# A change to a kernel

A Trainium2 kernel in raw Bass. Each change is traced through the code before it is run; then its result is given, and at the end why.

## The inputs

From the reference program:

~~~python
kernel_name = 'mk_sandwich_d2_jaxref_r4_773f9b'
~~~

The reference program's inputs, by name, type and shape:

~~~text
L0_attn_hidden_states: float32 [4, 512, 512]
L0_attn_in_proj_w: float32 [1024, 512]
L0_attn_gate_proj_w: float32 [1024, 512]
L0_attn_out_proj_w: float32 [512, 1024]
L0_attn_conv_weight: float32 [1024, 4]
L0_attn_conv_bias: float32 [1024]
L0_attn_dt_w: float32 [16, 64]
L0_attn_dt_b: float32 [16]
L0_attn_A_log: float32 [16, 64]
L0_attn_B: float32 [16, 64]
L0_attn_C: float32 [16, 64]
L0_attn_D: float32 [16, 64]
L0_ffn_gate_weight: float32 [8, 512]
L0_ffn_gate_up_weights: float32 [8, 704, 512]
L0_ffn_down_weights: float32 [8, 512, 352]
L0_ffn_shared_gate_up: float32 [1408, 512]
L0_ffn_shared_down: float32 [512, 704]
L1_attn_Wq: float32 [512, 2048]
L1_attn_Wk: float32 [512, 2048]
L1_attn_Wv: float32 [512, 2048]
L1_attn_Wa: float32 [512, 16]
L1_attn_ba: float32 [16]
L1_attn_Wb: float32 [512, 16]
L1_attn_bb: float32 [16]
L1_attn_Wg: float32 [512, 2048]
L1_attn_Wo: float32 [2048, 512]
L1_attn_qcw: float32 [2048, 4]
L1_attn_qcb: float32 [2048]
L1_attn_kcw: float32 [2048, 4]
L1_attn_kcb: float32 [2048]
L1_attn_vcw: float32 [2048, 4]
L1_attn_vcb: float32 [2048]
L1_attn_ln_w: float32 [128]
L1_attn_ln_b: float32 [128]
L1_ffn_switch_w: float32 [8, 262144]
L1_ffn_switch_b: float32 [8]
L1_ffn_w1: float32 [8, 32, 32]
L1_ffn_b1: float32 [8, 32]
L1_ffn_w2: float32 [8, 32, 32]
L1_ffn_b2: float32 [8, 32]
L1_ffn_w3: float32 [512, 512]
L1_ffn_b3: float32 [512]
~~~

## The kernel

This version passes the check below. Parts that the changes do not touch are left out, as marked.

~~~python
from contextlib import ExitStack
import concourse.bass as bass
from concourse import mybir
from concourse.alu_op_type import AluOpType as ALU
ACT = mybir.ActivationFunctionType
AX = mybir.AxisListType
F32 = mybir.dt.float32
U32 = mybir.dt.uint32
I32 = mybir.dt.int32
P = 128
DM = 512
KD = DM // P
NB = 4
SEQ = 512
TPB = SEQ // P
# ... lines 16 to 19 left out
TAPS = 4
# ... lines 21 to 26 left out
NH = 16
DH = 128
HG = 4
# ... lines 30 to 126 left out
def norm_y_scalar(e, n, r, eps):
    e.wait_ge(n.y_mv, TPB * r + TPB)
    e.activation(n.ln1[:, :], n.mv1[:, :, 1], ACT.Ln, bias=eps).then_inc(n.y_ln, 1)
    e.wait_ge(n.y_ln, r + 1)
    e.activation(n.rs1[:, :], n.ln1[:, :], ACT.Exp, scale=-0.5).then_inc(n.y_rstd, 1)
def norm_x_scalar(e, n, r, eps):
    e.wait_ge(n.x_mv, TPB * r + TPB)
    e.activation(n.ln2[:, :], n.mv2[:, :, 1], ACT.Ln, bias=eps).then_inc(n.x_ln, 1)
    e.wait_ge(n.x_ln, r + 1)
    e.activation(n.rs2[:, :], n.ln2[:, :], ACT.Exp, scale=-0.5).then_inc(n.x_rstd, 1)
# ... lines 137 to 174 left out
def phase_ssm(pr, con, XT):
# ... lines 176 to 178 left out
    T1 = TAPS - 1
    RS = 15
    with ExitStack() as st:
# ... lines 182 to 186 left out
        conv_w, conv_b = sb("conv_w", [P, CT, TAPS]), sb("conv_b", [P, CT])
# ... lines 188 to 192 left out
        conv = sb("conv", [P, 2, SEQ])
        xc, th = sb("xc", [P, CT, SEQ]), sb("th", [P, 2, CT, SEQ])
        soft = sb("soft", [P, 2, SEQ])
        pos = sb("pos", [P, 2, SEQ])
        dt = sb("dt", [P, 2, SEQ])
        decay = sb("decay", [P, 2, SEQ])
        drive = sb("drive", [P, 2, SEQ])
        skip = sb("skip", [P, 2, SEQ])
        state = sb("state", [P, 2, SEQ])
# ... lines 202 to 205 left out
        pj = [ps(f"pj{i}", [P, SEQ]) for i in range(2)]
        gt = ps("gt", [P, SEQ])
        dtp = [ps(f"dtp{i}", [P, SEQ]) for i in range(2)]
# ... lines 209 to 216 left out
        conv_step = sem("conv_step")
# ... lines 218 to 283 left out
        def _(e):
# ... lines 285 to 293 left out
            def project(m):
                b, c = m // CT, m % CT
                if m >= 2:
                    e.wait_ge(conv_step, (m - 1) * T1)
                for k in range(KD):
                    mm = e.matmul(pj[c % 2][:, :], w_in[:, k, c * P:(c + 1) * P], XT[:, b, k, :],
# ... lines 300 to 326 left out
            for h in range(NH2):
# ... lines 328 to 342 left out
                elif h + 1 < NB:
# ... lines 344 to 359 left out
        def _(e):
# ... lines 361 to 367 left out
            def first(m):
# ... lines 369 to 372 left out
                e.activation(conv[:, c % 2, :], pj[c % 2][:, :], ACT.Identity, bias=conv_b[:, c:c + 1],
                             scale=conv_w[:, c, TAPS - 1:TAPS]).then_inc(tap_done, 1)
# ... lines 375 to 377 left out
                e.activation(th[:, b % 2, c, :], gt[:, :], ACT.Tanh, scale=0.5).then_inc(gt_free, 1)
            def silu(m):
                c = m % CT
                e.wait_ge(conv_step, (m + 1) * T1)
# ... lines 382 to 384 left out
                e.activation(xc[:, c, :], conv[:, c % 2, :], ACT.Silu).then_inc(silu_done, 1)
            def step_size(m):
# ... lines 387 to 391 left out
                e.activation(s, z, ACT.Abs, bias=dt_b[:, c:c + 1]).then_inc(soft_step, 1)
                e.activation(pos[:, c % 2, :], z, ACT.Relu, bias=dt_b[:, c:c + 1]).then_inc(pos_done, 1)
                e.wait_ge(soft_step, 3 * m + 1)
                e.activation(s, s, ACT.Exp, scale=-1.0).then_inc(soft_step, 1)
                e.wait_ge(soft_step, 3 * m + 2)
                e.activation(s, s, ACT.Ln, bias=1.0).then_inc(soft_step, 1)
            def decays(m):
# ... lines 399 to 402 left out
                e.activation(decay[:, c % 2, :], dt[:, c % 2, :], ACT.Exp, scale=neg_a[:, c:c + 1]).then_inc(decay_done, 1)
            def take_y(b, t):
# ... lines 405 to 407 left out
                e.activation(y[:, t, :], yo[t % 2][:, :], ACT.Copy, scale=0.5).then_inc(y_free, 1)
# ... lines 409 to 446 left out
        def _(e):
# ... lines 448 to 491 left out
            def taps(m):
                c = m % CT
                e.wait_ge(tap_done, m + 1)
                for s in range(1, TAPS):
                    if s > 1:
                        e.wait_ge(conv_step, m * T1 + s - 1)
                    o = conv[:, c % 2, s:SEQ]
                    e.scalar_tensor_tensor(o, pj[c % 2][:, 0:SEQ - s], conv_w[:, c, TAPS - 1 - s:TAPS - s], o,
                                           ALU.mult, ALU.add).then_inc(conv_step, 1)
# ... lines 501 to 530 left out
            for h in range(NH2):
# ... lines 532 to 537 left out
                elif h < NB - 1:
# ... lines 539 to 611 left out
def phase_moe_shared(pr, con, XT, w_gu, gu_loaded, rt):
    nc, io = pr.nc, pr.io
    NF = NSH * len(FT)
    with ExitStack() as st:
# ... lines 616 to 622 left out
        hs = [sb(f"hs{i}", [P, SEQ]) for i in range(2)]
        act = sb("act", [P, NF, SEQ])
# ... lines 625 to 637 left out
        g_ps = [ps(f"g{i}", [P, SEQ]) for i in range(2)]
        u_ps = [ps(f"u{i}", [P, SEQ]) for i in range(2)]
        y_ps = [ps(f"y{i}", [P, DM]) for i in range(TPB)]
        as_tiles = lambda bank: bank[:, 0:NT * NE].rearrange("p (t e) -> p t e", e=NE)
        logits, earlier, in_tile = as_tiles(y_ps[0]), as_tiles(y_ps[1]), as_tiles(y_ps[2])
# ... lines 643 to 713 left out
            for dst, mask in ((earlier, "before"), (in_tile, "ones")):
# ... lines 715 to 821 left out
def phase_moe_experts(pr, con, w_gu, gu_loaded, rt):
    nc, io = pr.nc, pr.io
    NF = len(FT)
    with ExitStack() as st:
# ... lines 826 to 834 left out
        g_ps, u_ps = two(ps, "g", [P, SEQ]), two(ps, "u", [P, SEQ])
# ... lines 836 to 1030 left out
def phase_gates(pr, con, XT, tab):
    nc, io = pr.nc, pr.io
    with ExitStack() as st:
        sb = lambda n, s: pr.sb(st, "g_" + n, s)
        sem = lambda n: pr.sem("g_" + n)
        w_ab, bias = sb("w_ab", [P, KD, 2 * NH]), sb("bias", [P, 2 * NH])
# ... lines 1037 to 1046 left out
        def _(e):
            e.dma_start(w_ab[:, :, :], io["w_ab"]).then_inc(loaded, 16)
            e.dma_start(bias[:, :], io["b_ab"].partition_broadcast(P)).then_inc(loaded, 16)
# ... lines 1050 to 1063 left out
        def _(e):
# ... lines 1065 to 1070 left out
            e.activation(soft[:, :, :], soft[:, :, :], ACT.Exp, scale=-1.0).then_inc(soft_step, 1)
            e.wait_ge(soft_step, 2)
            e.activation(soft[:, :, :], soft[:, :, :], ACT.Ln, bias=1.0).then_inc(soft_step, 1)
# ... lines 1074 to 1077 left out
        def _(e):
            e.wait_ge(z_ready, 1)
            e.wait_ge(loaded, 32)
            e.tensor_tensor(z[:, :, :], z_ps[:, :, :], bias[:, :].unsqueeze(1).to_broadcast([P, NT, 2 * NH]), ALU.add).then_inc(z_done, 1)
# ... lines 1082 to 1090 left out
def phase_delta(pr, con, tab):
    nc, io = pr.nc, pr.io
    HC = HG * DH
    H4 = [P, HG, P]
    NR = NG * NB
    TAP_STEPS = TAPS - 1
    KEY_SCALE = DH ** -0.5
    CONVS = 3 * HG
# ... lines 1099 to 1105 left out
    with ExitStack() as st:
# ... lines 1107 to 1110 left out
        conv_t = [sb(f"conv_t{i}", [P, 3, HG, TAPS + 1]) for i in range(2)]
        ln_w, ln_b = sb("ln_w", [P, DH]), sb("ln_b", [P, DH])
        xs = [sb(f"xs{i}", [P, KD, SEQ]) for i in range(2)]
        heads = [{m: sb(f"{m}T{i}", [P, HG, SEQ]) for m in "kq"} for i in range(2)]
        values = sb("vT", [P, HG, SEQ])
        for pair in heads:
            pair["v"] = values
        gates = [sb(f"gate{i}", [P, TPB, HG, DH]) for i in range(2)]
        conv = sb("conv", [P, 4, SEQ])
        beta, log_decay, before, upto, whole = (sb(k, [P, TPB, HG]) for k in ("beta", "log_decay", "before", "upto", "whole"))
        masked_la, masked_b = sb("masked_la", [P, HG, P]), sb("masked_b", [P, HG, P])
        G = sb("G", [P, 2, HG, P])
        negL = sb("negL", [P, TPB, HG, P])
        A = sb("A", [P, TPB, HG, P])
        R, T = sb("R", [P, TPB, HG, P]), sb("T", [P, TPB, HG, P])
        Z = sb("Z", [P, TPB, HG, P])
        kd = sb("kd", [P, TPB - 1, HG, DH])
        negv = sb("negv", [P, TPB, HG, DH])
        S = sb("S", [P, HG, DH])
        err = sb("err", [P, HG, DH])
        o = sb("o", [P, TPB, HG, DH])
        oT = sb("oT", [P, HG, P])
        o_st, o_mv = sb("o_st", [P, NM, 6]), sb("o_mv", [P, NM, 2])
        o_ve, o_t, o_rs, o_nb = sb("o_ve", [P, NM]), sb("o_t", [P, NM]), sb("o_rs", [P, NM]), sb("o_nb", [P, NM])
        corners = err[:, :, :].rearrange("p h m -> p (h m)").rearrange("p (c h j) -> p c h j", c=TPB, h=HG)
        block_L = sb("block_L", [P, BB, BB])
        block_X = sb("block_X", [P, BB, BH])
        block_t = sb("block_t", [P, BB * BB // 7])
        block_one = sb("block_one", [P, BB, BH])
        flat_L = block_L[:, :, :].rearrange("p j i -> p (j i)")
        corner_T, corner_R = (flat_L[:, i * NM * BB:(i + 1) * NM * BB].rearrange("p (c h m) -> p c h m", c=TPB, h=HG) for i in range(2))
        one_of = [flat_L[:, i * BB * BH:(i + 1) * BB * BH].rearrange("p (j k) -> p j k", k=BH) for i in range(2)]
        upper_of, upper, lower = sb("upper_of", [P, TPB]), sb("upper", [P, 1]), sb("lower", [P, 1])
        pj = [ps(f"pj{i}", [P, SEQ]) for i in range(2)]
        kk_ps, kq_ps, d_ps, z_ps, r_ps, t_ps = (ps(k, [P, SEQ]) for k in ("kk", "kq", "d", "z", "r", "t"))
        by_head = lambda bank: bank[:, :].rearrange("p (h m) -> p h m", h=HG)
        kk, kq, d4, z4, r4, t4 = (by_head(x) for x in (kk_ps, kq_ps, d_ps, z_ps, r_ps, t_ps))
        p4 = [by_head(x) for x in pj]
        by_block = lambda bank: bank[:, :].rearrange("p (c h t) -> p c h t", c=TPB, h=HG)
        by_pair = lambda bank: bank[:, :].rearrange("p (c h t) -> p c h t", c=2, h=HG)
        z_block, r_block = [by_block(z_ps), by_block(d_ps)], [by_block(r_ps), by_block(kk_ps)]
        z_pair, r_pair, t_pair = [by_pair(z_ps), by_pair(d_ps)], [by_pair(r_ps), by_pair(kk_ps)], [by_pair(t_ps), by_pair(d_ps)]
        even_of = [slice(2 * BB * b, 2 * BB * b + BB) for b in range(2)]
# ... lines 1154 to 1160 stand in the diff
        w_ready = {m: sem(f"w_{m}_ready") for m in "kgqv"}
        ln_loaded = sem("ln_loaded")
        xs_loaded = [sem(f"xs_loaded{i}") for i in range(2)]
        ct_loaded = [sem(f"ct_loaded{i}") for i in range(2)]
        masks_made, cleared, halves_made = sem("masks_made"), sem("cleared"), sem("halves_made")
        tables = sem("tables")
        pj_ready, gp_ready = sem("pj_ready"), sem("gp_ready")
        tap_done = sem("tap_done")
        conv_step = sem("conv_step")
        silu_done = sem("silu_done")
        g_copied, g_done = sem("g_copied"), sem("g_done")
        la_masked, b_masked = sem("la_masked"), sem("b_masked")
        d_ready, decay_done, G_done = sem("d_ready"), sem("decay_done"), sem("G_done")
        kk_ready, L_done, A_done = sem("kk_ready"), sem("L_done"), sem("A_done")
        corner_cut = sem("corner_cut")
        sub_step = sem("sub_step")
        T_turned, R_turned = sem("T_turned"), sem("R_turned")
        T_done, R_done = sem("T_done"), sem("R_done")
        kt_ready, kd_done, vt_ready, v_done = sem("kt_ready"), sem("kd_done"), sem("vt_ready"), sem("v_done")
        zl_ready, zl_done = sem("zl_ready"), sem("zl_done")
        rl_ready, rl_done, rb_done = sem("rl_ready"), sem("rl_done"), sem("rb_done")
        tl_ready, tl_done = sem("tl_ready"), sem("tl_done")
        kS_ready, v_less = sem("kS_ready"), sem("v_less")
        qS_ready, qS_done = sem("qS_ready"), sem("qS_done")
        err_ready, err_done = sem("err_ready"), sem("err_done")
        dS_ready, S_done = sem("dS_ready"), sem("S_done")
        Ae_ready, o_done = sem("Ae_ready"), sem("o_done")
        o_stats, o_mean, o_rstd = sem("o_stats"), sem("o_mean"), sem("o_rstd")
        o_normed = sem("o_normed")
        o_gated = sem("o_gated")
        ot_ready = sem("ot_ready")
# ... lines 1192 to 1203 left out
        def _(e):
# ... lines 1205 to 1211 left out
            def load_round(q):
                e.dma_start(xs[q % 2][:, :, :], io["xt_d"][q % NB]).then_inc(xs_loaded[q % 2], 16)
                e.dma_start(conv_t[q % 2][:, :, :, :], io["conv_t"][q // NB]).then_inc(ct_loaded[q % 2], 16)
# ... lines 1215 to 1221 left out
            for r in range(NR):
                hg = r // NB
                before_next = r % NB == NB - 2 and hg + 1 < NG
                if before_next:
                    e.wait_ge(pj_ready, CONVS * (r + 1) + HG)
                    load_w("k", hg + 1)
                    w_here("k", hg + 1)
                if r + 2 < NR:
                    e.wait_ge(gp_ready, TPB * r + TPB)
                    e.wait_ge(conv_step, TAP_STEPS * (CONVS * (r + 1) + 2))
# ... lines 1232 to 1235 left out
                if before_next:
                    for i, m in ((1, "q"), (2, "v")):
                        e.wait_ge(pj_ready, CONVS * (r + 1) + HG * (i + 1))
# ... lines 1239 to 1241 left out
        def _(e):
            for s, k in ((conv_step, 2 * TAP_STEPS), (silu_done, 4), (ot_done, 2), (ot_stored, 16)):
# ... lines 1244 to 1281 left out
            def finish_gates(r, buf):
                for c in range(TPB):
                    e.wait_ge(g_copied, r * TPB + c + 1)
                    stand(e, pr.waits_passed)
                    e.tensor_scalar(gates[buf][:, c], gates[buf][:, c], 0.5, 0.5, ALU.mult, ALU.add).then_inc(g_done, 1)
            def gate_out(q, buf, c):
# ... lines 1288 to 1291 left out
                for i, (b, op) in enumerate(((over_heads(ln_w), ALU.mult), (over_heads(ln_b), ALU.add), (gates[buf][:, c], ALU.mult))):
# ... lines 1293 to 1295 left out
                    e.tensor_tensor(o[:, c], o[:, c], b, op).then_inc(o_gated, 1)
            def a_round(r, buf, last=False):
                for c in range(1, TPB):
                    mask_gates(r, c)
                finish_gates(r, buf)
                if after_first(r):
                    e.wait_ge(T_turned, r + 1)
                    stand(e, pr.waits_passed)
                    for c in range(TPB):
                        gate_out(r - 1, 1 - buf, c)
                if not last:
                    e.wait_ge(qS_done, (r + 1) * (TPB - 1))
                    stand(e, pr.waits_passed)
                    copy_tables(r + 1)
                    mask_gates(r + 1, 0)
            def first():
                copy_tables(0)
                mask_gates(0, 0)
            def tail(r, buf):
                a_round(r, buf, last=True)
                for c in range(TPB):
                    gate_out(r, buf, c)
            rounds(e, first, lambda r, buf, half: a_round(r, buf), tail)
        @block.tensor
        def _(e):
            def unit(q, xb, u, halves_=(0, 1), xs_at=None, gates_before=True):
                for half in halves_:
                    if half == 0:
                        if u == 0:
                            e.wait_ge(xs_loaded[xb], xs_at)
                        if u % HG == 0:
# ... lines 1327 to 1335 stand in the diff
                                      start=(k == 0), stop=(k == KD - 1))
                mm.then_inc(pj_ready, 1) if halves_[-1] == 1 else None
            def gate_piece(r, xb, i, last):
                if i == 0:
                    e.wait_ge(w_ready["g"], r + 1)
                if i < 2:
                    e.wait_ge(conv_step, TAP_STEPS * (CONVS * (r + 1) + (2 - i if last else 4 + i)))
                else:
                    e.wait_ge(g_copied, TPB * r + i - 1)
                for k in range(KD):
                    mm = e.matmul(pj[1 - i % 2][:, :], xs[xb][:, k, i * P:(i + 1) * P], w["g"][:, k, :], start=(k == 0), stop=(k == KD - 1))
                mm.then_inc(gp_ready, 1)
            def turn_out(q, c):
                n = q * TPB + c
                e.wait_ge(o_gated, 3 * n + 3)
                e.wait_ge(ot_done, n + 2)
                for h in range(HG):
                    mm = e.transpose(d4[:, h, :], o[:, c, h, :], con["ident"][:, :])
                mm.then_inc(ot_ready, 1)
            def a_round(r, buf, half, last=False):
                qT, kT, vT = (heads[buf][m] for m in "qkv")
                chunk = lambda a, h, c: a[:, h, c * P:(c + 1) * P]
                def next_unit(u, halves_=(0, 1)):
                    if not last:
                        unit(r + 1, 1 - buf, u, halves_, 16 * half + 16)
                e.wait_ge(silu_done, CONVS * r + 2 * HG + 4)
                for c in range(TPB):
                    n = r * TPB + c
                    if c > 0:
                        e.wait_ge(A_done, n)
                    elif after_first(r):
                        e.wait_ge(o_done, n)
                    for h in range(HG):
                        e.matmul(kk[:, h, :], chunk(kT, h, c), chunk(kT, h, c), start=True, stop=True)
                        mm = e.matmul(kq[:, h, :], chunk(kT, h, c), chunk(qT, h, c), start=True, stop=True)
                    mm.then_inc(kk_ready, 1)
                    e.wait_ge(la_masked, n + 1)
                    if c > 0:
                        e.wait_ge(decay_done, n)
                    elif after_first(r):
                        e.wait_ge(ot_done, (r - 1) * TPB + 2)
                    e.matmul(d4, con["after"][:, :], masked_la[:, :, :], start=True, stop=True).then_inc(d_ready, 1)
                    if c == TPB - 1:
                        gate_piece(r, buf, 0, last)
                    if c < TPB - 1:
# ... lines 1381 to 1385 left out
                        next_unit(c)
                gate_piece(r, buf, 1, last)
                e.wait_ge(silu_done, CONVS * r + CONVS + 4)
                for c in range(TPB):
# ... lines 1390 to 1397 left out
                    elif c == 2:
                        next_unit(HG - 1)
# ... lines 1400 to 1408 left out
                def r_blocks():
                    e.wait_ge(A_done, r * TPB + TPB)
# ... lines 1411 to 1413 left out
                    stand(e, pr.waits_passed)
                    for c in range(TPB):
                        for h in range(HG):
                            for b, (up, down) in enumerate(zip(even_of, odd_of)):
                                mm = e.matmul(r_block[b][up, c, h, :], Z[down, c, h, up], R[down, c, h, down], start=True, stop=True)
                                if c == TPB - 1 and h == HG - 1:
                                    mm.then_inc(rl_ready, 1)
                def turn_inverse(p):
                    if p == 0:
                        e.wait_ge(v_done, r * TPB + TPB)
                        e.wait_ge(R_done, TPB * r + TPB)
                        e.wait_ge(rl_done, 3 * r + 1)
                        e.wait_ge(rb_done, r + 1)
                        stand(e, pr.waits_passed)
                    for c in (2 * p, 2 * p + 1):
                        for h in range(HG):
                            mm = e.transpose(t_pair[p][:, c % 2, h, :], R[upper_half, c, h, :], con["ident"][upper_half, upper_half])
                    mm.then_inc(tl_ready, 1)
                def z_half(p):
                    e.wait_ge(tl_done, PAIRS * r + p + 1)
                    stand(e, pr.waits_passed)
                    for c in (2 * p, 2 * p + 1):
                        for h in range(HG):
                            mm = e.matmul(z_pair[p][lower_half, c % 2, h, :], negL[upper_half, c, h, lower_half],
                                          T[upper_half, c, h, upper_half], start=True, stop=True)
                    mm.then_inc(zl_ready, 1)
                def r_half(p):
                    e.wait_ge(zl_done, 4 * r + 3 + p)
                    stand(e, pr.waits_passed)
                    for c in (2 * p, 2 * p + 1):
                        for h in range(HG):
# ... lines 1445 to 1462 stand in the diff
                    n, m = r * TPB + c, r * (TPB - 1) + c
                    if c > 0:
                        e.wait_ge(S_done, HG * m)
                        if c == 1:
                            e.wait_ge(rl_done, 3 * r + 3)
                        for h in range(HG):
                            mm = e.matmul(r4[:, h, :], chunk(kT, h, c), S[:, h, :], start=True, stop=True)
                        mm.then_inc(kS_ready, 1)
                        for h in range(HG):
                            mm = e.matmul(t4[:, h, :], chunk(qT, h, c), S[:, h, :], start=True, stop=True)
                        mm.then_inc(qS_ready, 1)
                    if c > 0:
                        next_half(2 * c - 1)
                        e.wait_ge(v_less, HG * m)
                        e.wait_ge(err_done, n)
                    if c % 2 == 0:
                        e.wait_ge(rl_done, 3 * r + 2 + c // 2)
                    for h in range(HG):
                        mm = e.matmul(z4[:, h, :], R[:, c, h, :], negv[:, c, h, :], start=True, stop=True)
                    mm.then_inc(err_ready, 1)
                    next_half(2 * c)
                    if c == 0 and after_first(r):
# ... lines 1485 to 1491 stand in the diff
                        mm.then_inc(dS_ready, 1)
                    if c > 0:
                        e.wait_ge(o_done, n)
                    else:
                        e.wait_ge(rl_done, 3 * r + 3)
                    for h in range(HG):
                        mm = e.matmul(kk[:, h, :], A[:, c, h, :], err[:, h, :], start=True, stop=True)
                    mm.then_inc(Ae_ready, 1)
                    if c < TPB - 1 and after_first(r):
                        turn_out(r - 1, c + 1)
                next_half(2 * TPB - 1)
            def first():
                for u in range(CONVS):
                    unit(0, 0, u, (0, 1), 16, gates_before=False)
            def tail(r, buf):
                a_round(r, buf, None, last=True)
                for c in range(TPB):
                    turn_out(r, c)
            rounds(e, first, a_round, tail)
        @block.scalar
        def _(e):
            def gate(r, buf, c):
                e.wait_ge(gp_ready, TPB * r + c + 1)
                e.activation(gates[buf][:, c], p4[1 - c % 2], ACT.Tanh, scale=0.5).then_inc(g_copied, 1)
            def tap(q, buf, u, ct_at):
                m, h = u // HG, u % HG
                if u == 0:
                    e.wait_ge(ct_loaded[buf], ct_at)
                e.wait_ge(pj_ready, CONVS * q + u + 1)
                e.wait_ge(silu_done, CONVS * q + u + 1)
                e.activation(conv[:, u % 4, :], bank_of[u][:, :], ACT.Identity, bias=conv_t[buf][:, m, h, TAPS:TAPS + 1],
                             scale=conv_t[buf][:, m, h, TAPS - 1:TAPS]).then_inc(tap_done, 1)
            def silu(q, buf, u):
                e.wait_ge(conv_step, TAP_STEPS * (CONVS * q + u + 3))
                e.activation(heads[buf]["kqv"[u // HG]][:, u % HG, :], conv[:, u % 4, :], ACT.Silu).then_inc(silu_done, 1)
            def store(n, dst):
                e.wait_ge(ot_ready, n + 1)
                e.wait_ge(ot_stored, 16 * n + 16)
                e.activation(oT[:, :, :], d4, ACT.Copy).then_inc(ot_done, 1)
                e.wait_ge(ot_done, n + 3)
                stand(e, pr.waits_passed)
                e.dma_start(dst, oT[:, :, :]).then_inc(ot_stored, 16)
            def norm_apply(q, c):
                if c == 0:
                    e.wait_ge(o_rstd, (q + 1) * RSTD_STEPS)
                for h in range(HG):
                    i = c * HG + h
                    e.activation(o[:, c, h, :], o[:, c, h, :], ACT.Identity, bias=o_nb[:, i:i + 1],
                                 scale=o_rs[:, i:i + 1]).then_inc(o_normed, 1)
            ot_round = io["ot_d"].rearrange("g b c p h m -> (g b) c p h m")
            def a_round(r, buf, half, last=False):
                next_tap = lambda u: None if last else tap(r + 1, 1 - buf, u, 16 * half + 16)
                next_silu = lambda u: None if last else silu(r + 1, 1 - buf, u)
                def store_before(c):
                    if after_first(r):
                        store((r - 1) * TPB + c, ot_round[r - 1, c])
                e.preload_act_table_set("exp_and_others")
                for c in range(TPB):
                    n = r * TPB + c
                    e.wait_ge(d_ready, n + 1)
                    if c >= 2:
                        e.wait_ge(A_done, n - 1)
                        e.wait_ge(kd_done, r * (TPB - 1) + c - 1)
                    elif after_first(r):
                        e.wait_ge(A_done, n - 1)
                        e.wait_ge(kd_done, r * (TPB - 1))
                    e.activation(G[:, c % 2], d4, ACT.Exp).then_inc(decay_done, 1)
                    e.wait_ge(L_done, n + 1)
                    for q in range(TPB):
                        on_q = slice(32 * q, 32 * q + 32)
                        e.activation(corners[on_q, c, :, :], negL[on_q, c, :, on_q], ACT.Copy).then_inc(corner_cut, 1)
                    if c < TPB - 1:
                        next_tap(c)
                e.preload_act_table_set("silu_and_others")
                silu(r, buf, CONVS - 1)
                gate(r, buf, 0)
                for c in range(TPB - 1):
                    next_silu(c)
                    gate(r, buf, c + 1)
                    e.wait_ge(vt_ready, r * TPB + c + 1)
                    e.activation(negv[:, c], t4, ACT.Copy, scale=-1.0).then_inc(v_done, 1)
                    if after_first(r):
# ... lines 1574 to 1580 stand in the diff
                if after_first(r):
                    norm_apply(r - 1, TPB - 1)
                def spread(dst, src, q, done):
                    on_q = slice(32 * q, 32 * q + 32)
                    e.activation(dst[on_q, :, :, on_q].rearrange("p c h m -> p (c h) m"),
                                 src[on_q].rearrange("p c h m -> p (c h) m"), ACT.Copy).then_inc(done, 1)
                e.wait_ge(T_turned, r + 1)
                for q in (0, 2):
                    spread(T, corner_T, q, T_done)
# ... lines 1590 to 1613 stand in the diff
                    e.activation(err[:, :, :], z4, ACT.Copy, scale=-1.0).then_inc(err_done, 1)
                    if c > 0:
                        next_tap(2 * HG + c - 1)
                    if c != 1:
                        next_silu(2 * HG + max(c - 2, -1))
                    if c == 0:
                        store_before(0)
                    if c < TPB - 1:
                        store_before(c + 1)
                next_silu(CONVS - 2)
                next_tap(CONVS - 1)
            def first():
                e.preload_act_table_set("silu_and_others")
                for u in range(CONVS):
                    tap(0, 0, u, 16)
                    if u > 0:
                        silu(0, 0, u - 1)
            def tail(r, buf):
                a_round(r, buf, None, last=True)
                for c in range(TPB):
                    norm_apply(r, c)
                for c in range(TPB):
                    store(r * TPB + c, ot_round[r, c])
            rounds(e, first, a_round, tail)
            e.wait_ge(ot_stored, 16 * NR * TPB + 16)
        @block.vector
        def _(e):
            e.wait_ge(cleared, 4)
            e.tensor_reduce(upper[:, :], upper_of[:, :], AX.X, ALU.add).then_inc(halves_made, 1)
            e.wait_ge(halves_made, 1)
            e.tensor_scalar(lower[:, :], upper[:, :], -1.0, 1.0, ALU.mult, ALU.add).then_inc(halves_made, 1)
            e.wait_ge(halves_made, 2)
            e.tensor_scalar(block_one[:, :, :], one_of[0], lower[:, 0:1], None, ALU.mult).then_inc(halves_made, 1)
            e.wait_ge(halves_made, 3)
            e.scalar_tensor_tensor(block_one[:, :, :], one_of[1], upper[:, 0:1], block_one[:, :, :],
                                   ALU.mult, ALU.add).then_inc(halves_made, 1)
            e.wait_ge(halves_made, 4)
            def taps(q, buf, u, ct_at):
                m, h = u // HG, u % HG
                if u == 0:
                    e.wait_ge(ct_loaded[buf], ct_at)
                e.wait_ge(tap_done, CONVS * q + u + 1)
                for s in range(1, TAPS):
                    if s > 1:
                        e.wait_ge(conv_step, (CONVS * q + u + 2) * TAP_STEPS + s - 1)
# ... lines 1659 to 1673 stand in the diff
                    e.tensor_tensor(t, block_L[:, i + 1:BB, i].unsqueeze(2).to_broadcast([P, n, k]),
                                    block_X[:, i, 0:k].unsqueeze(1).to_broadcast([P, n, k]), ALU.mult).then_inc(sub_step, 1)
                    e.wait_ge(sub_step, step + 3 + 2 * i)
                    below = block_X[:, i + 1:BB, 0:k]
                    e.tensor_tensor(below, below, t, ALU.add).then_inc(sub_step, 1)
                e.wait_ge(sub_step, step + SUB_STEPS)
                e.transpose(corner_T.rearrange("p c h (k b) -> p k b (c h)", b=2), block_X[:, :, :].rearrange("p j k -> p k j")).then_inc(T_turned, 1)
                e.wait_ge(T_turned, r + 1)
                e.transpose(corner_R, corner_T).then_inc(R_turned, 1)
            def norm_stats(q, c):
                e.wait_ge(o_done, q * TPB + c + 1)
                for h in range(HG):
                    e.bn_stats(o_st[:, c * HG + h, :], o[:, c, h, :]).then_inc(o_stats, 1)
            def norm_mean(q):
                e.wait_ge(o_stats, NM * q + NM)
                stand(e, pr.waits_passed)
                for i in range(NM):
                    e.bn_aggr(o_mv[:, i, :], o_st[:, i, :]).then_inc(o_mean, 1)
            def norm_guess(q):
                e.wait_ge(o_mean, NM * q + NM)
                ve, t, g = o_ve[:, :], o_t[:, :], o_rs[:, :]
                step = q * RSTD_STEPS
                e.tensor_scalar(ve, o_mv[:, :, 1], EPS, None, ALU.add).then_inc(o_rstd, 1)
                e.wait_ge(o_rstd, step + 1)
                e.tensor_scalar(t.bitcast(I32), ve.bitcast(I32), 1, None, ALU.arith_shift_right).then_inc(o_rstd, 1)
                e.wait_ge(o_rstd, step + 2)
                e.tensor_scalar(g.bitcast(I32), t.bitcast(I32), -1.0, float(0x5f3759df), ALU.mult, ALU.add).then_inc(o_rstd, 1)
            def norm_refine(q, times):
                ve, t, g = o_ve[:, :], o_t[:, :], o_rs[:, :]
                step = q * RSTD_STEPS
                for i in times:
# ... lines 1705 to 1709 left out
                    e.tensor_scalar(t, t, -0.5, 1.5, ALU.mult, ALU.add).then_inc(o_rstd, 1)
                    e.wait_ge(o_rstd, step + 4 * i + 6)
                    e.tensor_tensor(g, g, t, ALU.mult).then_inc(o_rstd, 1)
            def norm_offset(q):
                e.wait_ge(o_rstd, (q + 1) * RSTD_STEPS - 1)
                e.scalar_tensor_tensor(o_nb[:, :], o_mv[:, :, 0], -1.0, o_rs[:, :], ALU.mult, ALU.mult).then_inc(o_rstd, 1)
            def norm_part(q, c):
                if c == 0:
                    norm_mean(q)
                elif c == 1:
                    norm_guess(q)
                    norm_refine(q, (0,))
                elif c == 2:
                    norm_refine(q, (1, 2))
                    norm_offset(q)
            def a_round(r, buf, half, last=False):
                next_taps = lambda u: None if last else taps(r + 1, 1 - buf, u, 16 * half + 16)
                for c in range(TPB):
                    n = r * TPB + c
                    e.wait_ge(decay_done, n + 1)
                    e.wait_ge(b_masked, n + 1)
                    e.tensor_tensor(G[:, c % 2], G[:, c % 2], masked_b[:, :, :], ALU.mult).then_inc(G_done, 1)
                    e.wait_ge(G_done, n + 1)
                    e.wait_ge(kk_ready, n + 1)
                    e.scalar_tensor_tensor(negL[:, c, :, 1:P], kk[:, :, 1:P], -KEY_SCALE * KEY_SCALE, G[:, c % 2, :, 0:P - 1],
                                           ALU.mult, ALU.mult).then_inc(L_done, 1)
                    e.scalar_tensor_tensor(A[:, c], kq, KEY_SCALE, G[:, c % 2], ALU.mult, ALU.mult).then_inc(A_done, 1)
                    if c < TPB - 1:
                        e.wait_ge(kt_ready, r * (TPB - 1) + c + 1)
                        e.scalar_tensor_tensor(kd[:, c], r4, KEY_SCALE, G[:, c % 2, :, P - 1:P].to_broadcast(H4), ALU.mult, ALU.mult).then_inc(kd_done, 1)
                    if after_first(r):
# ... lines 1741 to 1751 stand in the diff
                next_taps(HG + 3)
                for c in range(TPB):
                    n, m = r * TPB + c, r * (TPB - 1) + c
                    oc = o[:, c]
                    if c > 0:
                        e.wait_ge(kS_ready, m)
                        e.wait_ge(v_done, n + 1)
                        for h in range(HG):
                            e.scalar_tensor_tensor(negv[:, c, h, :], r4[:, h, :], before[:, c, h:h + 1], negv[:, c, h, :],
                                                   ALU.mult, ALU.add).then_inc(v_less, 1)
                        if after_first(r):
                            e.wait_ge(ot_ready, (r - 1) * TPB + c + 1)
                        e.wait_ge(qS_ready, m)
                        e.tensor_tensor(oc, t4, on_heads(upto, c), ALU.mult).then_inc(qS_done, 1)
                        norm_stats(r, c - 1)
                    if c < TPB - 1:
                        e.wait_ge(dS_ready, m + 1)
                        if c == 0:
                            e.tensor_copy(S[:, :, :], kq).then_inc(S_done, HG)
                        else:
                            for h in range(HG):
                                e.scalar_tensor_tensor(S[:, h, :], S[:, h, :], whole[:, c, h:h + 1], kq[:, h, :],
                                                       ALU.mult, ALU.add).then_inc(S_done, 1)
                    e.wait_ge(Ae_ready, n + 1)
                    if c == 0:
                        if after_first(r):
                            e.wait_ge(ot_ready, (r - 1) * TPB + 1)
                        e.tensor_copy(oc, kk).then_inc(o_done, 1)
                    else:
                        e.wait_ge(qS_done, m)
                        e.tensor_tensor(oc, oc, kk, ALU.add).then_inc(o_done, 1)
                    if c > 0:
                        next_taps(2 * HG + c - 1)
                norm_stats(r, TPB - 1)
                next_taps(CONVS - 1)
            def first():
                for u in range(CONVS):
# ... lines 1789 to 1883 left out
def phase_experts(pr, con, XT, route_part):
    nc, io = pr.nc, pr.io
    HB = P // FH
    with ExitStack() as st:
# ... lines 1888 to 1902 left out
        hidden = sb("hidden", [P, 2, 2, SEQ])
        mixed = sb("mixed", [P, KD, SEQ])
        y = sb("y", [P, TPB, DM])
        l_ps = ps("logits", [P, NB, NE])
        h_ps = [ps(f"h{i}", [P, SEQ]) for i in range(2)]
        o_ps = [ps(f"o{i}", [P, SEQ]) for i in range(2)]
# ... lines 1909 to 1973 left out
        def _(e):
            e.wait_ge(route, 4)
            e.activation(t["score"][:, :, :], t["score"][:, :, :], ACT.Exp).then_inc(route, 1)
            with e.Fori(0, NB) as b:
                for dc in range(KD):
                    for k in range(2):
                        e.wait_ge(h_ready, 8 * b + 2 * dc + k + 1)
                        stand(e, pr.waits_passed)
                        e.activation(hidden[:, dc % 2, k, :], h_ps[k][:, :], ACT.Gelu,
                                     bias=b1_sel[:, :, :].unsqueeze(3)[:, b, k, :]).then_inc(gelu_done, 1)
# ... lines 1984 to 2033 left out
def program(nc, io):
    for name in ("x1", "x2", "x3", "xn", "y_shared"):
        io[name] = nc.dram_tensor(name, [NB, SEQ, DM], F32).ap()
    io["xt_d"] = nc.dram_tensor("xt_d", [NB, P, KD, SEQ], F32).ap()
# ... lines 2038 to 2041 left out
    with pr.lasting as lasting:
        con = constants(pr, lasting)
        with ExitStack() as first:
            tab = gate_tables(pr, first)
            with ExitStack() as st:
                XT = pr.sb(st, "XT", [P, NB, KD, SEQ])
# ... lines 2048 to 2054 left out
        XT = pr.sb(lasting, "XT2", [P, NB, KD, SEQ])
# ... lines 2056 to 2058 left out
def host_layout(d):
# ... lines 2060 to 2068 left out
    o["conv_w"] = np.ascontiguousarray(g["L0_attn_conv_weight"].reshape(CT, P, TAPS).transpose(1, 0, 2))
# ... lines 2070 to 2084 left out
    for m in "qkvg":
        wm = g["L1_attn_W" + m].reshape(KD, P, NG, HG * DH)
        o["w_" + m] = np.ascontiguousarray(wm.transpose(2, 1, 0, 3))
    o["conv_t"] = np.ascontiguousarray(np.stack([np.concatenate([
        g[f"L1_attn_{m}cw"].reshape(NG, HG, DH, TAPS), g[f"L1_attn_{m}cb"].reshape(NG, HG, DH, 1)], -1) for m in "kqv"], 1).transpose(0, 3, 1, 2, 4))
# ... lines 2090 to 2100 left out
def kernel(**inputs):
# ... lines 2102 to 2110 left out
    io["out"] = nc.dram_tensor("out", [NB, SEQ, DM], F32, kind="ExternalOutput").ap()
# ... lines 2112 to 2114 left out
~~~

## The check

Each version is built for the chip and then run in the instruction-level simulator with its race detector on. The run must end, and the outputs must be finite and agree with the reference within bounds. A version can fail by a data race, a semaphore race, a deadlock, NaN or inf, wrong values, a read of memory that it has not written, or a refusal by the build. The simulator fills memory that was never written with NaN and refuses most reads of bytes that still belong to an earlier tile.

## Change 1, to the kernel above

~~~diff
--- before.py
+++ after.py
@@ -1154,7 +1154,10 @@
         odd_of = [slice(2 * BB * b + BB, 2 * BB * b + 2 * BB) for b in range(2)]
         upper_half, lower_half = slice(0, HB), slice(HB, P)
         bank_of = [pj[u % 2] for u in range(CONVS)]
-        bank_of[2 * HG - 1] = kq_ps
+        bank_of[HG + 1] = kq_ps
+        bank_of[HG + 2], bank_of[HG + 3] = pj[1], pj[0]
+        for u in range(2 * HG, CONVS):
+            bank_of[u] = pj[1 - u % 2]
         on_heads = lambda a, c: a[:, c, :].unsqueeze(2).to_broadcast(H4)
         over_heads = lambda m: m[:, :].unsqueeze(1).to_broadcast(H4)
         w_loaded = {m: sem(f"w_{m}_loaded") for m in "kgqv"}
@@ -1327,9 +1330,12 @@
                             e.wait_ge(w_ready["kqv"[u // HG]], q + 1)
                         if u in (HG - 1, HG) and gates_before:
                             e.wait_ge(g_copied, TPB * (q - 1) + u)
-                        elif u == 2 * HG - 1 and gates_before:
-                            e.wait_ge(A_done, TPB * q)
-                        elif u != 2 * HG - 1:
+                        elif u == HG + 1:
+                            if gates_before:
+                                e.wait_ge(A_done, TPB * q)
+                        elif u in (HG + 2, HG + 3):
+                            e.wait_ge(conv_step, TAP_STEPS * (CONVS * q + u))
+                        else:
                             e.wait_ge(conv_step, TAP_STEPS * (CONVS * q + u + 1))
                     for k in range(half * KD // 2, (half + 1) * KD // 2):
                         mm = e.matmul(bank_of[u][:, :], w["kqv"[u // HG]][:, k, (u % HG) * DH:(u % HG + 1) * DH], xs[xb][:, k, :],
@@ -1445,18 +1451,20 @@
                             mm = e.matmul(r_pair[p][upper_half, c % 2, h, :], Z[lower_half, c, h, upper_half],
                                           R[lower_half, c, h, lower_half], start=True, stop=True)
                     mm.then_inc(rl_ready, 1)
-                for u in range(HG, 2 * HG - 1):
+                for u in range(HG, HG + 2):
                     next_unit(u)
-                next_unit(2 * HG - 1, (0,))
                 z_blocks()
-                next_unit(2 * HG - 1, (1,))
+                next_unit(HG + 2, (0,))
                 r_blocks()
+                next_unit(HG + 2, (1,))
                 for p in range(PAIRS):
                     turn_inverse(p)
+                next_unit(HG + 3, (0,))
                 for p in range(PAIRS):
                     z_half(p)
                 for p in range(PAIRS):
                     r_half(p)
+                next_unit(HG + 3, (1,))
                 halves_left = [(2 * HG + v, half) for v in range(HG) for half in (0, 1)]
                 next_half = lambda k: next_unit(halves_left[k][0], (halves_left[k][1],))
                 for c in range(TPB):
@@ -1485,7 +1493,7 @@
                         turn_out(r - 1, 0)
                     e.wait_ge(err_done, n + 1)
                     if c == 0 and not last:
-                        e.wait_ge(conv_step, TAP_STEPS * (CONVS * (r + 1) + 2 * HG + 2))
+                        e.wait_ge(conv_step, TAP_STEPS * (CONVS * (r + 1) + 2 * HG))
                     if c < TPB - 1:
                         for h in range(HG):
                             mm = e.matmul(kq[:, h, :], kd[:, c, h, :], err[:, h, :], start=True, stop=True)
@@ -1574,7 +1582,6 @@
                         norm_apply(r - 1, c)
                 next_tap(HG - 1)
                 next_tap(HG)
-                next_silu(HG - 1)
                 e.wait_ge(vt_ready, r * TPB + TPB)
                 e.activation(negv[:, TPB - 1], t4, ACT.Copy, scale=-1.0).then_inc(v_done, 1)
                 next_tap(HG + 1)
@@ -1590,24 +1597,25 @@
                 e.wait_ge(R_turned, r + 1)
                 for q in (1, 3):
                     spread(R, corner_R, q, R_done)
-                next_tap(HG + 2)
                 for b, (up, down) in enumerate(zip(even_of, odd_of)):
                     e.wait_ge(zl_ready, 4 * r + b + 1)
                     e.activation(Z[down, :, :, up], z_block[b][down], ACT.Copy).then_inc(zl_done, 1)
                 for q in (0, 2):
                     spread(R, corner_R, q, R_done)
-                next_silu(HG)
-                next_tap(HG + 3)
+                next_silu(HG - 1)
                 e.wait_ge(rl_ready, 4 * r + 2)
                 e.activation(R[even_of[1], :, :, odd_of[1]], r_block[1][even_of[1]], ACT.Copy).then_inc(rb_done, 1)
+                next_tap(HG + 2)
                 for p in range(PAIRS):
                     e.wait_ge(tl_ready, PAIRS * r + p + 1)
                     e.activation(T[upper_half, 2 * p:2 * p + 2, :, upper_half], t_pair[p][upper_half], ACT.Copy).then_inc(tl_done, 1)
                 for p in range(PAIRS):
                     e.wait_ge(zl_ready, 4 * r + 3 + p)
                     e.activation(Z[lower_half, 2 * p:2 * p + 2, :, upper_half], z_pair[p][lower_half], ACT.Copy).then_inc(zl_done, 1)
+                next_silu(HG)
                 next_silu(HG + 1)
                 next_silu(HG + 2)
+                next_tap(HG + 3)
                 for c in range(TPB):
                     n = r * TPB + c
                     e.wait_ge(err_ready, n + 1)
@@ -1659,15 +1667,13 @@
                     oc = conv[:, u % 4, s:SEQ]
                     e.scalar_tensor_tensor(oc, bank_of[u][:, 0:SEQ - s], conv_t[buf][:, m, h, TAPS - 1 - s:TAPS - s], oc,
                                            ALU.mult, ALU.add).then_inc(conv_step, 1)
-            def diagonal_inverse(r, taps_at):
+            def diagonal_inverse(r):
                 step = r * SUB_STEPS
                 mats = lambda a: a.rearrange("p c h j -> p j (c h)")
                 e.tensor_copy(block_X[:, :, :], block_one[:, :, :]).then_inc(sub_step, 1)
                 e.wait_ge(corner_cut, TPB * (r * TPB + TPB))
                 e.transpose(block_L[:, :, :], mats(corners[:, :, :, :]).unsqueeze(2).to_broadcast([P, BB, 2, NM])).then_inc(sub_step, 1)
                 for i in range(BB - 1):
-                    if i in taps_at:
-                        taps_at[i]()
                     n, k = BB - 1 - i, i // 2 + 1
                     t = block_t[:, 0:n * k].rearrange("p (j k) -> p j k", k=k)
                     e.wait_ge(sub_step, step + 2 + 2 * i)
@@ -1741,11 +1747,12 @@
                         norm_part(r - 1, c)
                     if c < TPB - 1:
                         next_taps(c)
-                diagonal_inverse(r, {24: lambda: next_taps(HG - 1), 27: lambda: next_taps(HG)})
-                next_taps(HG + 1)
-                next_taps(HG + 2)
+                diagonal_inverse(r)
+                for u in range(HG - 1, HG + 2):
+                    next_taps(u)
                 e.wait_ge(rl_ready, 4 * r + 1)
                 e.tensor_copy(R[even_of[0], :, :, odd_of[0]], r_block[0][even_of[0]]).then_inc(rl_done, 1)
+                next_taps(HG + 2)
                 for p in range(PAIRS):
                     e.wait_ge(rl_ready, 4 * r + 3 + p)
                     e.tensor_copy(R[upper_half, 2 * p:2 * p + 2, :, lower_half], r_pair[p][upper_half]).then_inc(rl_done, 1)
~~~

### Trace

1. The hunks in order.
 - Bank table: `bank_of[5]` becomes kq_ps, 6 and 7 become pj[1] and pj[0], and 8..11 become `pj[1 - u % 2]`.
 - `unit`: the A_done wait moves from u = 7 to u = 5, u = 6 and 7 get a conv_step wait one unit earlier, and all others fall in the `else`.
 - PE order: units 4 and 5 come whole, then z_blocks; the halves of 6 and 7 are spread between r_blocks, turn_inverse, z_half and r_half.
 - PE before dS: the conv_step threshold drops from 2*HG + 2 to 2*HG.
 - ACT: `next_silu(HG - 1)` moves later.
 - ACT: tap 6, silu 4 and tap 7 move later.
 - DVE: `diagonal_inverse` loses its interleaved taps.
 - DVE: taps 3, 4, 5 follow the inverse and taps 6 follow the rl_done copy.

2. Semaphore values. The start-up adds 6 to conv_step and 4 to silu_done. With TAP_STEPS = 3 and CONVS = 12, the end of taps(q, u) leaves conv_step = 6 + 3(12q + u + 1) = 3(12q + u + 3). A wait on 3(12q + X) therefore means that the taps of unit X - 3 are finished. silu(q, u) leaves silu_done = 12q + u + 5.

3. The new bank table, written out: 0 pj0, 1 pj1, 2 pj0, 3 pj1, 4 pj0, 5 kq, 6 pj1, 7 pj0, 8 pj1, 9 pj0, 10 pj1, 11 pj0. Gate pieces use `pj[1 - i % 2]`: 0 pj1, 1 pj0, 2 pj1, 3 pj0. On the PE, units 0, 1, 2 of round r + 1 come first, then gate 0, gate 1, the later gates with unit 3, then 4 to 11.

4. Does each unit from 3 to 11 wait for its bank's last reader?
 - Unit 3 (pj1) waits g_copied 4(q-1) + 3, gate 2 on pj1. Good.
 - Unit 4 (pj0) waits 4(q-1) + 4, gate 3 on pj0. Good.
 - Unit 5 (kq) waits A_done 4q, all four reads of kq in that round. Good.
 - Unit 6 (pj1) waits 3(12q + 6), unit 3. Good.
 - Unit 7 (pj0) waits 3(12q + 7), unit 4. Good.
 - Unit 8 (pj1) waits 3(12q + 9), unit 6 on pj1. Unit 9 waits unit 7 on pj0, 10 waits 8, 11 waits 9. All match.
 Conv_step for unit u also implies that the ACT tap read is over, because `taps` waits `tap_done` first.

5. Units 0 to 2 of the next round. Unit 2 (pj0) waits 3(12q + 3), unit 0 on pj0. Unit 1 (pj1) waits 3(12q + 2), unit 11 of q - 1, which is later than unit 10 on pj1. Unit 0 (pj0) takes the `else`: `e.wait_ge(conv_step, TAP_STEPS * (CONVS * q + u + 1))` = 3(12q + 1), which is X - 3 = -2, unit 10 of round q - 1. In the old table unit 10 had pj0, so this was the right one. In the new table unit 10 has pj1 and unit 11 has pj0. Is unit 11's read of pj0 ordered before unit 0's write by anything else?

6. First trip, r = 0, q = 1. `first` issues unit 11 into pj0. DVE runs taps(0, 11): three `scalar_tensor_tensor` reads of `bank_of[11]` = pj0, raising conv_step from 39 to 42. PE unit 0 of q = 1 waits conv_step >= 39, which is met before the first of those three. The PE's other waits before `next_unit(0)` are:
 - `silu_done, CONVS * r + 2 * HG + 4` = 12, which is silu(0, 7).
 - `la_masked` 1, from gpsimd's `first`.
 - For u = 0, xs_loaded and w_ready["k"] >= 2, which belong to loading.
 None follows taps(0, 11). The PE does not wait for A_done, L_done or decay_done at c = 0 in the printed lines.

7. A middle trip, r = 5, q = 6. DVE ends a_round(4) with o_done for c = 3, then `next_taps` of unit 10, `norm_stats`, and `next_taps(CONVS - 1)`. PE at c = 0 waits `o_done, n` = 20, raised before taps of 10. silu_done >= 72 is silu(5, 7). la_masked >= 21 follows qS_done 15, also before those taps. ot_done (r-1)*4 + 2 = 18 concerns earlier stores. Unit 0's conv_step wait is 3*73 = 219, the end of taps(5, 10); taps(5, 11) ends at 222. The same hole is open.

8. Could the left-out lines close it? Lines 1381 to 1385 hold the transposes behind kt_ready and cannot be read. At c = 0 the previous reads of r4 are already closed by `e.wait_ge(v_less, HG * m)` in the previous round, so r4 gives no need for a wait on new DVE work. The sync queue does wait for conv_step 3(12(r+1) + 2), the end of unit 11, but after gp_ready 4r + 4, which comes later than unit 0; it cannot release unit 0. Nothing printed orders the pair, and the stale threshold is the only wait aimed at this bank.

9. Also ACT: tap(q-1, 11) reads pj0 with `e.activation(conv[:, u % 4, :], bank_of[u]...)`. Unit 0's 39 does not imply it either, since taps(10) finishes before DVE waits for tap_done of 11. The Trainium skill's page on PSUM says that a TensorE write and a VectorE or ScalarE access to one bank and quadrant at once is a collision, not arbitrated. Both accesses cover all 128 partitions of pj0.

10. kq before dS: the wait 3(12(r+1) + 8) is unit 5, the one that now uses kq_ps. Closed.

11. Is there a deadlock in the new order? DVE: inverse, taps 3, 4, 5, rl copy, taps 6, rl copies, `next_taps(HG + 3)`. ACT: taps 3, 4, 5, spreads, silu 3 (needs taps 3), rb copy, tap 6, tl, zl, silu 4, 5, 6, tap 7. Tap 6 needs silu_done 12q + 7 (silu 2), and tap 7 needs silu 3; both are earlier on ACT. PE unit 6 needs taps 3, and unit 7 needs taps 4, which DVE reaches without waiting for r_blocks. turn_inverse needs rl_done and rb_done, neither behind unit 7. z_half needs tl_done, after tap 6, whose pj_ready comes before turn_inverse. r_half needs zl_done, which ACT raises before silu 4. No cycle appears.

12. Split accumulation of 6 and 7: between the halves the PE writes z, d, r, kk and t banks, never pj1 or pj0 respectively, so no start flag clears a half sum. Conv slots are u % 4, and the silu waits in `tap` are unchanged. Closed.

13. Weighing. The new order is free of cycles and units 1 to 11 have matching waits. Unit 0 overwrites pj0 with only unit 10 finished, while unit 11's tap and taps may still read it, from the first round on. A race detector reports this unordered pair whatever the timing, before any value is compared. The remaining doubt is the five unseen lines. The forecast is a data race on pj[0].

Verdict before the run: it fails with a data race (chance of passing: 6 in 100).

### Result

The version failed with a data race.

~~~text
PsumBankConflict: PSUM bank conflict (core 0): PE WRITE(c_ps_pj0) and the earlier Activation READ(c_ps_pj0) both use PSUM bank 0, partitions 0-31, and nothing orders them: the earlier instruction is Activation instruction #542 and engine PE is only synchronized with Activation instructions through #540.
Prior Instruction I-7733 : ACT Activation wait:S[c_silu_done]>=12 out=[dt.float32@c_conv_set+1536:[[2048, 128], [1, 512]]] in=[dt.float32@c_ps_pj0_set:[[512, 128], [1, 512]], dt.float32@c_conv_t0_set+59:[[60, 128], [1, 1]], dt.float32@c_conv_t0_set+58:[[60, 128], [1, 1]], 0] func=ActivationFunctionType.Identity  update:S[c_tap_done]++1
Current Instruction I-5864 :  PE Matmult wait:S[c_conv_step]>=39 out=[dt.float32@c_ps_pj0_set:[[512, 128], [1, 512]]] in=[dt.float32@c_xs1_set:[[2048, 128], [1, 512]], dt.float32@c_w_k_set:[[2048, 128], [1, 128]]] start_tensor_calc=True stop_tensor_calc=False tile_size=(128, 128) tile_position=(0, 0) 
~~~

## Trying a fix

Steps 5, 6 and 9 already found it: Activation instruction #542 (I-7733), tap(0, 11), reads `c_ps_pj0`, while PE write I-5864, unit 0 of round 1, waits for `c_conv_step` >= 39, hence reaches only #540. Unit 0 must wait for 42. In the last round, `gate_piece` 1 keeps the same stale threshold, masked by piece 0.

~~~diff
--- before.py
+++ after.py
@@ -1337,5 +1337,5 @@
                             e.wait_ge(conv_step, TAP_STEPS * (CONVS * q + u))
                         else:
-                            e.wait_ge(conv_step, TAP_STEPS * (CONVS * q + u + 1))
+                            e.wait_ge(conv_step, TAP_STEPS * (CONVS * q + max(u + 1, 2)))
                     for k in range(half * KD // 2, (half + 1) * KD // 2):
                         mm = e.matmul(bank_of[u][:, :], w["kqv"[u // HG]][:, k, (u % HG) * DH:(u % HG + 1) * DH], xs[xb][:, k, :],
@@ -1346,5 +1346,5 @@
                     e.wait_ge(w_ready["g"], r + 1)
                 if i < 2:
-                    e.wait_ge(conv_step, TAP_STEPS * (CONVS * (r + 1) + (2 - i if last else 4 + i)))
+                    e.wait_ge(conv_step, TAP_STEPS * (CONVS * (r + 1) + (2 if last else 4 + i)))
                 else:
                     e.wait_ge(g_copied, TPB * r + i - 1)
~~~

Unit 0 now waits for all taps of the previous unit 11, and those follow its ACT tap through `tap_done`. The vector engine issues them before `a_round(r)`, so no cycle forms. At q = 0 the threshold is 6, exactly what start-up supplies. The last gate 1 repeats a count that gate 0 has already awaited. The other banks, conv slots and split sums check out; the remaining risk is an ordering in left-out lines that the first fault hid. Chance of passing: 88 in 100.

The patched version passed the check.

The check finds no unordered bank access in the patched version; it was not run on a chip. The patch cures the fault and gives up unit 0's overlap with the reads of unit 11. "Unit 0 must wait for 42" holds only while both share `pj[0]`; moving one to another bank was also open. The `gate_piece` hunk adds no order, since piece 0 already awaits that count, and was not tested alone.

## Why change 1 failed

The deciding rule is that the PE must be ordered after the last readers, on ACT and DVE, of the bank that it overwrites. It comes from the message and the code. Before the change unit 10 was in `pj[0]`, so the unchanged wait of unit 0 guarded the right bank, and unit 1's wait guarded `pj[1]`. A chip could be harmed, by a collision or by overwritten sums (not run).

The trace in hindsight. The forecast was right, by the right cause. Step 5 decided it, and steps 6 and 7 recount correctly. Step 6 put the DVE reads first; the message names the ACT read, which step 9 covers.

Step 12 is false in "the PE writes z, d, r, kk and t banks": `turn_inverse`, the writer of t, is issued after unit 6's second half and before unit 7's first. So r and kk fall between unit 6's halves, and z, d, r and kk between unit 7's. Step 1 is too broad in "all others fall in the `else`": with `gates_before`, units 3 and 4 keep their `g_copied` wait, as step 4 uses. Step 4 is too broad in "all four reads of kq in that round": A_done counts the four reads into `A`, while the reads into `S` come after unit 5, once the dS matmuls have written the bank.

Step 8 guessed at the left-out lines; the result settles that they do not order the pair. The trace did not look at the last round's `gate_piece`, where piece 1 relied on the wait of piece 0. Step 11's absence of a cycle is borne out by the patched version, which keeps the change's order.

To carry over. When a rotation of PSUM banks over units is permuted, recompute for the first units of the next round which unit last used each bank, and compare it with the unit that the unchanged wait threshold reaches. If the threshold falls short, another wait may still order the pair, as the wait of piece 0 did for piece 1.
